# GpSimd program reworked: the low-half W splits are grouped behind waits on earlier Pool work

A Trainium2 kernel in raw Bass, reviewed for correctness before it was run.

## The reference

~~~python
import numpy as np
import jax
import jax.numpy as jnp
def _softmax(x, axis=-1):
    return jax.nn.softmax(x, axis=axis)
def _gelu(x):
    return jax.nn.gelu(x, approximate=True)
def _silu(x):
    return jax.nn.silu(x)
def _sigmoid(x):
    return jax.nn.sigmoid(x)
def _layernorm(x, axis=-1, eps=1e-5):
    m = jnp.mean(x, axis=axis, keepdims=True)
    v = jnp.var(x, axis=axis, keepdims=True)
    return (x - m) / jnp.sqrt(v + eps)
def _scatter_add(tgt, idx, src, axis=0):
    return tgt.at[idx].add(src)
def _segment_sum(src, seg, n):
    return jax.ops.segment_sum(src, seg, n)
kernel_name = 'mk_rec_standalone_d1_rec_724ae1'
def setup_inputs(seed: int = 0):
    np.random.seed(seed)
    _w = jnp.asarray
    def _rec_inputs():
        import jax
        import jax.numpy as jnp
        _rk = jax.random.key(seed)
        r_feature_emb = 7.22013e-05 + 1.00017 * jax.random.normal(jax.random.fold_in(_rk, 1), (4096, 32, 64), jnp.float32)
        return r_feature_emb
    r_feature_emb = _rec_inputs()
    def _L0_rec_setup():
        import jax, jax.numpy as jnp
        import numpy as np
        from itertools import combinations
        NUM_FIELDS = 32
        EMBED = 64
        PAIRS = np.array(list(combinations(range(NUM_FIELDS), 2)), dtype=np.int32)
        key = jax.random.key(seed)
        k1, k2 = jax.random.split(key)
        feature_emb = jax.random.normal(k1, (4096, NUM_FIELDS, EMBED), dtype=jnp.float32)
        W = jax.random.normal(k2, (PAIRS.shape[0], EMBED, EMBED), dtype=jnp.float32) * (1.0 / np.sqrt(EMBED))
        return {'feature_emb': feature_emb, 'W': W}
    _L0_rec_all = _L0_rec_setup()
    _L0_rec_in = {k: v for k, v in _L0_rec_all.items() if k in ('W', )}
    del _L0_rec_all
    return {
        "r_feature_emb": r_feature_emb,
        "L0_rec_W": _L0_rec_in["W"],
    }
def reference(r_feature_emb, L0_rec_W):
    import jax
    import jax.numpy as jnp
    def _L0_rec_ref(feature_emb, W):
        import jax, jax.numpy as jnp
        import numpy as np
        from itertools import combinations
        NUM_FIELDS = 32
        EMBED = 64
        PAIRS = np.array(list(combinations(range(NUM_FIELDS), 2)), dtype=np.int32)
        idx_i = jnp.asarray(PAIRS[:, 0])
        idx_j = jnp.asarray(PAIRS[:, 1])
        v_i = feature_emb[:, idx_i, :]
        v_j = feature_emb[:, idx_j, :]
        proj = jnp.einsum('bpe,pfe->bpf', v_i, W)
        return proj * v_j
    y = _L0_rec_ref(r_feature_emb, L0_rec_W)
    return y
_drawn_inputs = setup_inputs
def setup_inputs(seed=0):
    import zlib
    import numpy as np
    out = dict(_drawn_inputs(seed))
    spreads = {}
    factors = {}
    for name, (base, spread) in spreads.items():
        noise = np.random.default_rng([zlib.crc32(name.encode()), seed]).standard_normal(out[name].shape)
        drawn = base * np.exp(spread * noise) if base else spread * noise
        out[name] = jnp.asarray(drawn.astype(out[name].dtype))
    for name, factor in factors.items():
        out[name] = (out[name] * factor).astype(out[name].dtype)
    return out
~~~

## The kernel before

This version failed with a data race:

~~~text
RaceCondition: Serialization hazard (Pool instruction with Q7 core 4 reading SBUF partitions 64-79 then Pool instruction with Q7 core 0 reading SBUF partitions 64-79): the earlier instruction is Pool instruction #8 and engine Pool is only synchronized with Pool instructions through #5 when the current instruction issues; two Q7 cores both reading, or both writing, the same 16 SBUF partitions at the same time can corrupt data and hang the Pool engine (seen on trn2 hardware). Make the Pool engine wait for the earlier instruction's completion before it issues the current one.
Earlier instruction:
I-812 :  PL TensorTensor wait:S[x_high_ready]>=1 out=[dt.float32@x_parts_set+64:[[4096, 128], [128, 2], [1, 64]]] in=[dt.float32@x_rows_set:[[4096, 128], [1, 128]], dt.float32@x_parts_set:[[4096, 128], [128, 2], [1, 64]]] op=AluOpType.subtract  update:S[x_low_ready]++1
Current instruction:
I-814 :  PL TensorTensor wait:S[w_high1_ready]>=1 out=[dt.float32r@w_set+2032128:[[31744, 64], [1, 512]]] in=[dt.float32@w_raw_set+163840:[[2560, 64], [1, 512]], dt.float32@w_set+2032128:[[31744, 64], [1, 512]]] op=AluOpType.subtract  update:S[w_low1_ready]++1
~~~

~~~python
from contextlib import ExitStack
import concourse.bass as bass
from concourse import mybir
F32 = mybir.dt.float32
F32R = mybir.dt.float32r
MULT = mybir.AluOpType.mult
SUBTRACT = mybir.AluOpType.subtract
NOT_EQUAL = mybir.AluOpType.not_equal
COPY = mybir.ActivationFunctionType.Copy
P = 128
BATCH, FIELDS, EMBED = 4096, 32, 64
TILES = BATCH // P
PAIRS = FIELDS * (FIELDS - 1) // 2
COLS = PAIRS * EMBED
BANK = 512
HALF = 512
CHUNK = 2 * HALF
CHUNKS = COLS // CHUNK
UNIT_PAIRS = 24
UNIT_COLS = UNIT_PAIRS * EMBED
PSUM_SLOTS = 2
STAGES = 5
RAW_SLOTS = 5
GROUPS = FIELDS // 2
TURN_SLOTS = 2
XT_SLOTS = 4
AHEAD_GROUP = 2
AHEAD_W = 3
CHUNKS_AT_ONCE = 2
SPLIT_LOWER_AT = 20
SPLIT_UPPER_AT = 1
def first_pair(i):
    return i * (FIELDS - 1) - i * (i - 1) // 2
def plan():
    units = []
    for i in range(FIELDS - 1):
        pairs = FIELDS - 1 - i
        if pairs > UNIT_PAIRS:
            first = (pairs + 1) // 2
            units += [[(i, i + 1, first)], [(i, i + 1 + first, pairs - first)]]
        elif sum(p[2] for p in units[-1]) + pairs <= UNIT_PAIRS and pairs < UNIT_PAIRS // 2 + 1:
            units[-1].append((i, i + 1, pairs))
        else:
            units.append([(i, i + 1, pairs)])
    start = [first_pair(u[0][0]) + u[0][1] - u[0][0] - 1 for u in units] + [PAIRS]
    return [(u, s * EMBED, (e - s) * EMBED) for u, s, e in zip(units, start, start[1:])]
UNITS = plan()
N = len(UNITS)
assert N % PSUM_SLOTS == 0 and N % STAGES == 0 and GROUPS % XT_SLOTS == 0
ROUNDS = N // STAGES
FIRST_UNIT_OF_GROUP = [min(u for u in range(N) for p in UNITS[u][0] if p[0] // 2 == g)
                       for g in range(GROUPS)]
LAST_UNIT_OF_GROUP = [max(u for u in range(N) for p in UNITS[u][0] if p[0] // 2 == g)
                      for g in range(GROUPS)]
FIRST_UNIT_OF_CHUNK = [max(u for u in range(N) if UNITS[u][1] <= k * CHUNK) for k in range(CHUNKS)]
LAST_CHUNK_OF_UNIT = [(UNITS[u][1] + UNITS[u][2] - 1) // CHUNK for u in range(N)]
def groups_asked_at(u):
    ahead, v = divmod(u + AHEAD_GROUP, N)
    return [(ahead, g) for g in range(GROUPS) if FIRST_UNIT_OF_GROUP[g] == v]
assert SPLIT_LOWER_AT >= FIRST_UNIT_OF_GROUP[GROUPS // 2 - 1] - AHEAD_GROUP
def groups_asked_before():
    return [g for g in range(GROUPS) if FIRST_UNIT_OF_GROUP[g] < AHEAD_GROUP]
def chunks_asked_at(u):
    return [k for k in range(CHUNKS_AT_ONCE, CHUNKS) if max(FIRST_UNIT_OF_CHUNK[k] - AHEAD_W, 0) == u]
def group_fields(g):
    return [i for i in (2 * g, 2 * g + 1) if i < FIELDS - 1]
def matmul_pieces(unit, start):
    pieces, col = [], 0
    for i, _, pairs in unit:
        end, stretches = col + pairs * EMBED, []
        while col < end:
            n = min(end, (col // BANK + 1) * BANK) - col
            stretches.append((col, start + col, n))
            col += n
        pieces.append((i, stretches))
    return pieces
def build(nc, x, wt, out):
    with ExitStack() as ctx:
        def sbuf(name, shape, dtype=F32):
            return ctx.enter_context(nc.sbuf_tensor(name, shape, dtype))
        def psum(name, cols):
            return ctx.enter_context(nc.psum_tensor(name, [P, cols], F32))
        def sem(name):
            return ctx.enter_context(nc.semaphore(name))
        w = sbuf("w", [P, COLS], F32R)
        w_raw = sbuf("w_raw", [P, RAW_SLOTS, HALF])
        x_rows = sbuf("x_rows", [P, 2, FIELDS * EMBED])
        x_parts = sbuf("x_parts", [P, FIELDS, 2, EMBED], F32R)
        x_turned = sbuf("x_turned", [P, XT_SLOTS, 2, 2, P], F32R)
        stage = sbuf("stage", [P, STAGES, UNIT_COLS])
        identity = sbuf("identity", [P, P])
        products = [psum(f"products{s}", UNIT_COLS) for s in range(PSUM_SLOTS)]
        turned = [psum(f"turned{s}", BANK)[:, 0:2 * P].rearrange("p (i b) -> p i b", i=2)
                  for s in range(TURN_SLOTS)]
        x_group0_landed = sem("x_group0_landed")
        x_landed = [sem(f"x_landed{s}") for s in range(2)]
        w_landed = [sem(f"w_landed{s}") for s in range(RAW_SLOTS)]
        identity_zeroed = sem("identity_zeroed")
        identity_ready = sem("identity_ready")
        w_high0_ready = sem("w_high0_ready")
        w_high1_ready = sem("w_high1_ready")
        w_low0_ready = sem("w_low0_ready")
        w_low1_ready = sem("w_low1_ready")
        x_high_ready = sem("x_high_ready")
        x_low_ready = sem("x_low_ready")
        group_turned = sem("group_turned")
        group_ready = sem("group_ready")
        unit_multiplied = sem("unit_multiplied")
        unit_done = sem("unit_done")
        stored = [sem(f"stored{s}") for s in range(STAGES)]
        block = ctx.enter_context(nc.Block())
        def over_tiles(engine, step):
            step(0, 0, True, False)
            with engine.Fori(0, (TILES - 2) // 2) as n:
                step(2 * n + 1, 1, False, False)
                step(2 * n + 2, 0, False, False)
            step(TILES - 1, 1, False, True)
        def x_landings(t, buffer):
            return (t - buffer) * 8 + 16
        lower, upper = slice(0, EMBED), slice(EMBED, P)
        def w_cols(k, half):
            return slice(k * CHUNK + half * HALF, k * CHUNK + (half + 1) * HALF)
        def wait_for_w(engine, k):
            engine.wait_ge(w_low0_ready, k + 1)
            engine.wait_ge(w_low1_ready, k + 1)
            engine.wait_ge(w_high1_ready, 2 * (k + 1))
        def splits(t, half):
            return 2 * t + half + 2
        def fields_of(half):
            return half * FIELDS // 2, (half + 1) * FIELDS // 2
        @block.sync
        def _(sp):
            def load_x(t, buffer):
                sp.dma_start(x_rows[:, buffer, :], x[bass.ds(t * P, P), :]).then_inc(x_landed[buffer], 16)
            def load_w(k):
                if k >= RAW_SLOTS:
                    wait_for_w(sp, k - RAW_SLOTS)
                sp.dma_start(w_raw[:, k % RAW_SLOTS, :], wt[:, k * HALF:(k + 1) * HALF]) \
                    .then_inc(w_landed[k % RAW_SLOTS], 16)
            def tile(t, buffer, first, last):
                for u, (_, start, cols) in enumerate(UNITS):
                    if first:
                        for k in chunks_loaded_at(u):
                            load_w(k)
                    sp.wait_ge(unit_done, t * N + u + 1)
                    sp.dma_start(out[bass.ds(t * P, P), start:start + cols], stage[:, u % STAGES, 0:cols]) \
                        .then_inc(stored[u % STAGES], 16)
                    if u == 0 and not last:
                        load_x(t + 1, 1 - buffer)
            def chunks_loaded_at(u):
                ks = chunks_asked_at(u)
                return [k + RAW_SLOTS for k in (ks if u else [*range(CHUNKS_AT_ONCE), *ks])
                        if k + RAW_SLOTS < CHUNKS]
            sp.dma_start(x_rows[:, 0, 0:2 * EMBED], x[0:P, 0:2 * EMBED]).then_inc(x_group0_landed, 16)
            load_w(0)
            sp.dma_start(x_rows[:, 0, 2 * EMBED:], x[0:P, 2 * EMBED:]).then_inc(x_landed[0], 16)
            for k in range(1, RAW_SLOTS):
                load_w(k)
            over_tiles(sp, tile)
            for s in range(STAGES):
                sp.wait_ge(stored[s], 16 * ROUNDS * TILES)
        @block.gpsimd
        def _(pool):
            nc.gpsimd.memset(identity[:, :], 0.0).then_inc(identity_zeroed, 1)
            pool.wait_ge(identity_zeroed, 1)
            nc.gpsimd.affine_select(out=identity[:, :], in_=identity[:, :], compare_op=NOT_EQUAL, fill=1.0,
                                    base=0, pattern=[[-1, P]], channel_multiplier=1).then_inc(identity_ready, 1)
            def split_low(buffer, a, b, highs):
                pool.wait_ge(x_high_ready, highs)
                nc.gpsimd.tensor_tensor(
                    x_parts[:, a:b, 1, :].bitcast(F32),
                    x_rows[:, buffer, a * EMBED:b * EMBED].rearrange("p (i e) -> p i e", e=EMBED),
                    x_parts[:, a:b, 0, :].bitcast(F32), SUBTRACT).then_inc(x_low_ready, 1)
            def split_w_low(k):
                pool.wait_ge(w_high1_ready, 2 * k + 1)
                nc.gpsimd.tensor_tensor(w[upper, w_cols(k, 1)], w_raw[upper, k % RAW_SLOTS, :],
                                        w[upper, w_cols(k, 1)].bitcast(F32), SUBTRACT).then_inc(w_low1_ready, 1)
            def tile(t, buffer, first, last):
                for u in range(N):
                    if first:
                        for k in chunks_asked_at(u):
                            split_w_low(k)
                    if u == SPLIT_UPPER_AT:
                        split_low(buffer, *fields_of(1), splits(t, 1))
                    if u == SPLIT_LOWER_AT and not last:
                        split_low(1 - buffer, *fields_of(0), splits(t + 1, 0))
            split_low(0, 0, 2, 1)
            split_w_low(0)
            split_low(0, 2, FIELDS // 2, splits(0, 0))
            for k in range(1, CHUNKS_AT_ONCE):
                split_w_low(k)
            over_tiles(pool, tile)
        @block.scalar
        def _(act):
            def split_high(buffer, a, b):
                nc.scalar.activation(
                    x_parts[:, a:b, 0, :],
                    x_rows[:, buffer, a * EMBED:b * EMBED].rearrange("p (i e) -> p i e", e=EMBED),
                    COPY).then_inc(x_high_ready, 1)
            def split_high_half(t, buffer, half, first):
                act.wait_ge(x_landed[buffer], x_landings(t, buffer))
                if not first:
                    act.wait_ge(group_turned, (t - 1) * GROUPS + (half + 1) * GROUPS // 2)
                split_high(buffer, *fields_of(half))
            def evacuate(t, g, first):
                act.wait_ge(group_turned, t * GROUPS + g + 1)
                if not first:
                    behind, before = divmod(g - XT_SLOTS, GROUPS)
                    act.wait_ge(unit_multiplied, (t + behind) * N + LAST_UNIT_OF_GROUP[before] + 1)
                n = len(group_fields(g))
                for rows, swapped, source in ((slice(0, P), 0, slice(0, P)), (lower, 1, upper), (upper, 1, lower)):
                    nc.scalar.activation(x_turned[rows, g % XT_SLOTS, swapped, 0:n, :],
                                         turned[g % TURN_SLOTS][source, 0:n, :], COPY) \
                        .then_inc(group_ready, 1)
            def round_w(k):
                act.wait_ge(w_landed[k % RAW_SLOTS], 16 * (k // RAW_SLOTS + 1))
                raw = w_raw[:, k % RAW_SLOTS, :]
                nc.scalar.activation(w[lower, w_cols(k, 0)], raw[lower, :], COPY).then_inc(w_high0_ready, 1)
                nc.scalar.activation(w[upper, w_cols(k, 1)], raw[upper, :], COPY).then_inc(w_high1_ready, 1)
                nc.scalar.activation(w[lower, w_cols(k, 1)], raw[upper, :], COPY).then_inc(w_high1_ready, 1)
            def tile(t, buffer, first, last):
                for u in range(N):
                    for ahead, g in groups_asked_at(u):
                        if not (last and ahead):
                            evacuate(t + ahead, g, first and not ahead and g < XT_SLOTS)
                    if first:
                        for k in chunks_asked_at(u):
                            round_w(k)
                    if u == SPLIT_UPPER_AT:
                        split_high_half(t, buffer, 1, first)
                    if u == SPLIT_LOWER_AT and not last:
                        split_high_half(t + 1, 1 - buffer, 0, False)
            act.wait_ge(x_group0_landed, 16)
            split_high(0, 0, 2)
            round_w(0)
            for g in groups_asked_before():
                evacuate(0, g, True)
            act.wait_ge(x_landed[0], x_landings(0, 0))
            split_high(0, 2, FIELDS // 2)
            for k in range(1, CHUNKS_AT_ONCE):
                round_w(k)
            over_tiles(act, tile)
        @block.tensor
        def _(pe):
            def transpose(t, g, first):
                if first and g == 0:
                    pe.wait_ge(x_low_ready, 1)
                elif g in (0, GROUPS // 2) or first and g == 1:
                    pe.wait_ge(x_low_ready, splits(t, g // (GROUPS // 2)))
                if not first or g >= TURN_SLOTS:
                    pe.wait_ge(group_ready, 3 * (t * GROUPS + g - TURN_SLOTS + 1))
                for n, i in enumerate(group_fields(g)):
                    parts = x_parts[:, i, :, :].bitcast(F32).rearrange("p s e -> p (s e)")
                    last = nc.tensor.transpose(turned[g % TURN_SLOTS][:, n, :], parts, identity[:, :])
                last.then_inc(group_turned, 1)
            def multiply(t, u, first):
                unit, start, _ = UNITS[u]
                for g in range(GROUPS):
                    if FIRST_UNIT_OF_GROUP[g] == u:
                        pe.wait_ge(group_ready, 3 * (t * GROUPS + g + 1))
                if first:
                    wait_for_w(pe, LAST_CHUNK_OF_UNIT[u])
                if not first or u >= PSUM_SLOTS:
                    pe.wait_ge(unit_done, t * N + u - PSUM_SLOTS + 1)
                slot = products[u % PSUM_SLOTS]
                for i, stretches in matmul_pieces(unit, start):
                    for swapped in range(2):
                        weights = x_turned[:, i // 2 % XT_SLOTS, swapped, i % 2, :]
                        for c, wc, n in stretches:
                            last = nc.tensor.matmul(slot[:, c:c + n], weights, w[:, wc:wc + n],
                                                    start=(swapped == 0), stop=(swapped == 1))
                last.then_inc(unit_multiplied, 1)
            def tile(t, buffer, first, last):
                for u in range(N):
                    for ahead, g in groups_asked_at(u):
                        if not (last and ahead):
                            transpose(t + ahead, g, first and not ahead)
                    multiply(t, u, first)
            pe.wait_ge(identity_ready, 1)
            for g in groups_asked_before():
                transpose(0, g, True)
            over_tiles(pe, tile)
        @block.vector
        def _(dve):
            def split_w_low(k):
                dve.wait_ge(w_high0_ready, k + 1)
                nc.vector.tensor_tensor(w[upper, w_cols(k, 0)], w_raw[lower, k % RAW_SLOTS, :],
                                        w[lower, w_cols(k, 0)].bitcast(F32), SUBTRACT).then_inc(w_low0_ready, 1)
            def tile(t, buffer, first, last):
                if first:
                    for k in range(CHUNKS_AT_ONCE):
                        split_w_low(k)
                    dve.wait_ge(x_group0_landed, 16)
                dve.wait_ge(x_landed[buffer], x_landings(t, buffer))
                for u, (unit, _, _) in enumerate(UNITS):
                    if first:
                        for k in chunks_asked_at(u):
                            split_w_low(k)
                    dve.wait_ge(unit_multiplied, t * N + u + 1)
                    if not first or u >= STAGES:
                        dve.wait_ge(stored[u % STAGES], (t * ROUNDS + u // STAGES) * 16)
                    col = 0
                    for _, j, pairs in unit:
                        n = pairs * EMBED
                        done = nc.vector.tensor_tensor(stage[:, u % STAGES, col:col + n],
                                                       products[u % PSUM_SLOTS][:, col:col + n],
                                                       x_rows[:, buffer, j * EMBED:j * EMBED + n], MULT)
                        col += n
                    done.then_inc(unit_done, 1)
            over_tiles(dve, tile)
def kernel(r_feature_emb, L0_rec_W):
    import numpy as np
    import concourse.bacc as bacc
    from concourse.bass_utils import run_bass_kernel_spmd
    x = np.ascontiguousarray(r_feature_emb).reshape(BATCH, FIELDS * EMBED)
    w = np.asarray(L0_rec_W).reshape(CHUNKS, 2, HALF, EMBED)
    wt = np.ascontiguousarray(w.transpose(1, 3, 0, 2)).reshape(P, COLS // 2)
    nc = bacc.Bacc("TRN2", target_bir_lowering=False, num_devices=1)
    x_dram = nc.dram_tensor("x", x.shape, F32, kind="ExternalInput").ap()
    wt_dram = nc.dram_tensor("wt", wt.shape, F32, kind="ExternalInput").ap()
    out_dram = nc.dram_tensor("out", (BATCH, COLS), F32, kind="ExternalOutput").ap()
    build(nc, x_dram, wt_dram, out_dram)
    result = run_bass_kernel_spmd(nc, [{"x": x, "wt": wt}], core_ids=[0])
    return result.results[0]["out"].reshape(BATCH, PAIRS, EMBED)
~~~

## The change

The kernel computes every field-pair projection as float32r matmuls on high and low parts of x and W, with GpSimd producing the low parts of x (128 partitions) and of half of each W chunk (partitions 64–127). Those two kinds of Pool instruction map Q7 cores to different partitions, so they must not overlap. The new helper `split_w_lows` waits for the x splits issued so far, runs a batch of W splits, then waits for the last of them before the next x split. The wait values come from `splits(...)` and the chunk number, so each switch between the two layouts is fenced.

~~~diff
--- before.py
+++ after.py
@@ -174,23 +174,26 @@
             def split_w_low(k):
                 pool.wait_ge(w_high1_ready, 2 * k + 1)
                 nc.gpsimd.tensor_tensor(w[upper, w_cols(k, 1)], w_raw[upper, k % RAW_SLOTS, :],
                                         w[upper, w_cols(k, 1)].bitcast(F32), SUBTRACT).then_inc(w_low1_ready, 1)
+            def split_w_lows(chunks, splits_before):
+                if chunks:
+                    pool.wait_ge(x_low_ready, splits_before)
+                    for k in chunks:
+                        split_w_low(k)
+                    pool.wait_ge(w_low1_ready, chunks[-1] + 1)
             def tile(t, buffer, first, last):
                 for u in range(N):
                     if first:
-                        for k in chunks_asked_at(u):
-                            split_w_low(k)
+                        split_w_lows(chunks_asked_at(u), splits(0, u > SPLIT_UPPER_AT) + (u > SPLIT_LOWER_AT))
                     if u == SPLIT_UPPER_AT:
                         split_low(buffer, *fields_of(1), splits(t, 1))
                     if u == SPLIT_LOWER_AT and not last:
                         split_low(1 - buffer, *fields_of(0), splits(t + 1, 0))
             split_low(0, 0, 2, 1)
-            split_w_low(0)
+            split_w_lows([0], 1)
             split_low(0, 2, FIELDS // 2, splits(0, 0))
-            for k in range(1, CHUNKS_AT_ONCE):
-                split_w_low(k)
-            over_tiles(pool, tile)
+            split_w_lows([*range(1, CHUNKS_AT_ONCE)], splits(0, 0))
         @block.scalar
         def _(act):
             def split_high(buffer, a, b):
                 nc.scalar.activation(
~~~

## The check

The check is the build for the chip, then a run in the instruction-level simulator with its race detector on. The run must end, and the outputs must be finite and agree with the reference within bounds. The ways it can end:

A. it passes
B. a data race: two accesses to the same memory (SBUF, PSUM or DRAM) that nothing orders, a PSUM bank conflict among them
C. a semaphore race: a wait that different increments can meet, or an increment or clear that is not ordered with a wait and can change what the wait sees
D. deadlock or hang: instructions wait on each other for ever, whether the build finds the cycle, the simulator stops, or the run times out
E. NaN or inf turns up in an output or on the way
F. wrong values: finite, but they differ from the reference by more than the check allows
G. a read of memory that was never written or still holds another tile's data, or an access out of bounds
H. the build refuses the kernel: no space, an operand or instruction that the hardware rules do not allow, or a check of the builder such as low-precision accumulation
I. the chip stops the program with an error

## The review, before the run

**Fences in the Pool prologue.** `split_low` covers partitions 0–127, so core k works on partitions 16k to 16k+15. `split_w_low` covers `w[upper, ...]`, so core 0 starts at partition 64. Each switch between them needs a completion wait.
- `split_low(0, 0, 2, 1)` raises `x_low_ready` to 1, and `split_w_lows([0], 1)` waits for 1.
- Chunk 0 raises `w_low1_ready` to 1, and the helper waits for `chunks[-1] + 1` = 1.
- The second `split_low` raises `x_low_ready` to 2, and the next helper call waits for `splits(0, 0)` = 2.

The reported hazard is closed here. Only Pool increments either semaphore, so no other increment can satisfy these waits.

**Fence formula inside `tile`.** `splits(0, u > SPLIT_UPPER_AT) + (u > SPLIT_LOWER_AT)` gives 2 for u ≤ 1, 3 for u = 2..20 and 4 after that. This matches the x splits issued before each point of tile 0, because at equality the W split comes before the x split in the code.

**Where `tile` is called on Pool (least trust).** The old block ended with `over_tiles(pool, tile)`. The diff removes that line along with the loop `for k in range(1, CHUNKS_AT_ONCE)`. Only `split_w_lows([*range(1, CHUNKS_AT_ONCE)], splits(0, 0))` takes their place. In the new code `tile` is defined for Pool, but nothing calls it before `@block.scalar`. The hunk counts (23 old lines, 26 new) agree with the deletion.

Pool therefore stops with `w_low1_ready` = 2 and `x_low_ready` = 2.

**Consequences with numbers.** Unit 0 covers columns 0–1023, unit 1 covers 1024–1983 and unit 2 covers 1984–2943. `LAST_CHUNK_OF_UNIT` is therefore 0, 1, 2.
- PE runs units 0 and 1, and transposes group 1 at u = 2 (its wait `x_low_ready` ≥ 2 holds). It then enters `wait_for_w(pe, 2)`, which needs `w_low1_ready` ≥ 3. That never comes.
- SP at u = 0 of tile 0 loads chunks 5, 6, 7, 8. Chunks 5 and 6 need W chunks 0 and 1 finished, which holds. `load_w(7)` calls `wait_for_w(sp, 2)` and needs `w_low1_ready` ≥ 3. SP stops before its first output store.
- DVE evacuates units 0 and 1, then waits for `unit_multiplied` ≥ 3.
- ACT rounds chunks up to 6, then waits for `w_landed[2]` ≥ 32 for chunk 7, which SP never issues.

No remaining engine can raise `w_low1_ready`. Even without the W wait, the upper-half x split of tile 0 and all x splits of later tiles would be missing. Group 8's transpose needs `x_low_ready` ≥ 3.

**Races before the stall.**
- `w_raw` slots 0 and 1 are refilled only after `w_low0_ready`, `w_low1_ready` and `w_high1_ready` cover DVE, Pool and ACT reads of chunks 0 and 1. Safe.
- Reads of `w` for units 0 and 1 are covered by the same three semaphores. The ACT write behind `w_high0_ready` is covered through DVE's wait. Safe.
- `x_turned` slots 0 and 1 are written once, and PE waits for `group_ready` in threes. Safe.
- PSUM uses two 3-bank product slots and two 1-bank transpose slots, exactly 8 banks. Units 0 and 1 use different slots, and DVE waits for `unit_multiplied` before it reads each unit's slot, so PE and DVE do not meet in a bank. Safe.
- DVE's W split has both inputs in the lower partitions, so they share a start quadrant. Safe.
- `stage` slots 0 and 1 are written once and never stored. Safe.

**Build and numerics.** The earlier version built and ran into the simulator. The change adds only waits and drops a call, and an uncalled local function is legal Python. Numerics are never reached.

Chances: A 1%, B 2%, C 1%, D 94%, E 0%, F 1%, G 0%, H 1%, I 0%.
Forecast: D

## The result

The version deadlocked.

~~~text
DeadlockException: Deadlock detected!
simulate(): machine quiescent with 23 timeline(s) still parked — deadlock:
  core 0 I-1471: parked on SemWait { wait: SyncWait { sync_type: semaphore, id: 113, ant_name: Some("w_low1_ready"), wait_mode: sem_ge_imm, wait_value: Some(3), wait_reg: None }, receive_overhead_ns: 12 }
  core 0 I-2854: parked on SemWait { wait: SyncWait { sync_type: semaphore, id: 118, ant_name: Some("unit_multiplied"), wait_mode: sem_ge_imm, wait_value: Some(3), wait_reg: None }, receive_overhead_ns: 7 }
  core 0 I-2856: parked on DeviceAcquire { device: Engine { engine: DVE, component: WAIT_STAGE }, role: OTHER, parts: DeviceParts { mask: 65535, mode: 0 } }
  core 0 I-2858: parked on DeviceAcquire { device: Engine { engine: DVE, component: WAIT_STAGE }, role: OTHER, parts: DeviceParts { mask: 65535, mode: 0 } }
  core 0 I-2860: parked on DeviceAcquire { device: Engine { engine: DVE, component: WAIT_STAGE }, role: OTHER, parts: DeviceParts { mask: 65535, mode: 0 } }
  core 0 I-2862: parked on DeviceAcquire { device: Engine { engine: DVE, component: WAIT_STAGE }, role: OTHER, parts: DeviceParts { mask: 65535, mode: 0 } }
  core 0 I-2864: parked on DeviceAcquire { device: Engine { engine: DVE, component: WAIT_STAGE }, role: OTHER, parts: DeviceParts { mask: 65535, mode: 0 } }
  core 0 I-2866: parked on DeviceAcquire { device: Engine { engine: DVE, component: WAIT_STAGE }, role: OTHER, parts: DeviceParts { mask: 65535, mode: 0 } }
  core 0 I-3496: parked on SemWait { wait: SyncWait { sync_type: semaphore, id: 96, ant_name: Some("barrier_Pool_Activation_PE_DVE_SP_gather"), wait_mode: sem_ge_imm, wait_value: Some(4), wait_reg: None }, receive_overhead_ns: 8 }
  core 0 I-69: parked on SemWait { wait: SyncWait { sync_type: semaphore, id: 113, ant_name: Some("w_low1_ready"), wait_mode: sem_ge_imm, wait_value: Some(3), wait_reg: None }, receive_overhead_ns: 0 }
  core 0 I-868: parked on SemWait { wait: SyncWait { sync_type: semaphore, id: 105, ant_name: Some("w_landed2"), wait_mode: sem_ge_imm, wait_value: Some(32), wait_reg: None }, receive_overhead_ns: 8 }
  core 0 I-869: parked on DeviceAcquire { device: Engine { engine: Activation, component: WAIT_STAGE }, role: OTHER, parts: DeviceParts { mask: 65535, mode: 0 } }
  core 0 I-870: parked on DeviceAcquire { device: Engine { engine: Activation, component: WAIT_STAGE }, role: OTHER, parts: DeviceParts { mask: 65535, mode: 0 } }
  core 0 I-872: parked on DeviceAcquire { device: Engine { engine: Activation, component: WAIT_STAGE }, role: OTHER, parts: DeviceParts { mask: 65535, mode: 0 } }
[cut]
~~~

## The repair

A later version passed the same check. Against the failing version:

~~~diff
--- before.py
+++ after.py
@@ -193,6 +193,7 @@
             split_w_lows([0], 1)
             split_low(0, 2, FIELDS // 2, splits(0, 0))
             split_w_lows([*range(1, CHUNKS_AT_ONCE)], splits(0, 0))
+            over_tiles(pool, tile)
         @block.scalar
         def _(act):
             def split_high(buffer, a, b):
~~~

## Why

**The fault.** The old GpSimd block ended with a loop over `split_w_low(k)` and then `over_tiles(pool, tile)`. The diff replaces both with one line, `split_w_lows([*range(1, CHUNKS_AT_ONCE)], splits(0, 0))`. `tile` is still defined for Pool, but nothing calls it. Pool therefore issues only its prologue: the two instructions that build the identity matrix, the x splits for fields 0–1 and 2–15, and the W splits for chunks 0 and 1.

`w_low1_ready` is incremented only by Pool's `split_w_low`. It ends at 2, and `x_low_ready` also ends at 2.

**Order of events.** In code order, Pool's last action is the wait at the end of `split_w_lows`, `pool.wait_ge(w_low1_ready, chunks[-1] + 1)`, which needs 2 and is met. The W split of chunk 2 would come next, at u = 0 of tile 0, and is never issued. There is no cycle: the other engines wait, directly or through one another, for a producer whose program has already ended.

- PE multiplies units 0 and 1, whose last chunks are 0 and 1. Unit 2 covers columns 1984–2943, so `wait_for_w(pe, 2)` needs `w_low1_ready` ≥ 3.
- SP at u = 0 of tile 0 loads chunks 5, 6, 7 and 8. `load_w(7)` calls `wait_for_w(sp, 2)`, which also needs 3, and this comes before SP's first output store.
- ACT reaches `round_w(7)` at u = 4. It waits for `w_landed[2]` ≥ 16 · (7 // 5 + 1) = 32, an increment only SP's unissued load would give.
- DVE at u = 2 waits for `unit_multiplied` ≥ 3, which PE would give.

The message shows these values: two waits on `w_low1_ready` with `wait_value: Some(3)`, one on `w_landed2` with 32, and one on `unit_multiplied` with 3. The `DeviceAcquire` lines are DVE and Activation instructions waiting for `WAIT_STAGE`. They fit a queue behind each engine's stalled instruction.

I-3496 waits for 4 on a barrier whose name lists five engines. That fits Pool having finished its program while the other four have not. The message does not name the engine of that wait, or of the two `w_low1_ready` waits. Those assignments are inferred from the values and the code.

**The repair.** One line, `over_tiles(pool, tile)`, goes back after the last prologue call. Pool then issues the W splits for chunks 2–30. It also issues one upper x split in each of 32 tiles and a lower x split in 31 of them. `x_low_ready` ends at 2 + 32 + 31 = 65, which equals `splits(31, 1)`. Every wait now has its producer, so this cures the fault and does not merely silence the check.

**What is unrelated.** The helper `split_w_lows` and its wait values stay the same in the passing version and do not cause the deadlock. They address the earlier serialization hazard. In the first error, I-812 has the shape of `split_low(0, 0, 2, 1)`, and I-814 writes `w` at 64 · 31744 + 512, which is `split_w_low(0)`. The `x_low_ready` wait inside `split_w_lows([0], 1)` now stands between these two. Because the repaired version passed, the in-tile formula for `splits_before` also held under the race detector.

**Not settled.** The end of the message is cut, so further parked waits are not shown. Nothing printed says why the call disappeared.

## On a chip

The fault would also hang a chip, because the kernel's code leaves PE and SP waiting for a third increment of `w_low1_ready` that no instruction makes. The Trainium skill's page "Debugging Trainium Hangs" lists unsatisfiable semaphore waits among the causes of kernel hangs, and the run would end in an execution timeout. No chip run is shown.

## The review in hindsight

The review was right. The deciding step was reading the removed lines of the diff as closely as the added ones: "In the new code `tile` is defined for Pool, but nothing calls it before `@block.scalar`." It checked this against the hunk's line counts, so the missing call could not be put down to a shortened display.

It then turned the absence into final semaphore values, `w_low1_ready` = 2 and `x_low_ready` = 2, and found the first unmet wait of each engine. Those values, 3 for PE and SP, 32 on `w_landed[2]` and 3 on `unit_multiplied`, are the ones the tool printed.

It also judged the new fences safe on their own. The repair supports that, since it leaves them untouched and passes.

No real flaw stands out. The review did not mention the closing barrier at which Pool appears to be parked, but nothing in the forecast depended on it.

## What to carry to other kernels

When a change rewrites the end of one engine's program, read the deleted lines first and confirm that every locally defined step function is still called. For each semaphore the changed engine raises, work out its final count and compare it with the largest wait on any other engine. Added fences can be entirely correct while the work they guard is no longer issued. When many waits are parked, check whether one of them is on a semaphore whose only producer has already run to its end.
